# A change to a kernel

A Trainium2 kernel in raw Bass. Each change is traced through the code before it is run; then its result is given, and at the end why.

## The inputs

From the reference program:

~~~python
kernel_name = 'mk_seq_postln_d1_jaxref_r4_a786d5'
_drawn_inputs = setup_inputs
def setup_inputs(seed: int=0):
    np.random.seed(seed)
    _w = jnp.asarray
    def _L0_attn_setup():
        import jax, jax.numpy as jnp
        import numpy as np
        B, N, E, H = (2, 512, 256, 16)
        D = E // H
        LN_EPS = 1e-05
        key = jax.random.key(seed)
        k1, k2 = jax.random.split(key)
        x = jax.random.normal(k1, (B, N, E), dtype=jnp.float32)
        gamma = jnp.ones((E,), dtype=jnp.float32)
        beta = jnp.zeros((E,), dtype=jnp.float32)
        w_qkv = jax.random.normal(k2, (3 * E, E), dtype=jnp.float32) * E ** (-0.5)
        return {'x': x, 'gamma': gamma, 'beta': beta, 'w_qkv': w_qkv}
    _L0_attn_in = _L0_attn_setup()
    def _L0_ffn_setup():
        import jax, jax.numpy as jnp
        import numpy as np
        D_IN, D_HID = (256, 1024)
        def _ternary(key, shape):
            return jax.random.randint(key, shape, -1, 2).astype(jnp.float32)
        def _tlin(x, w, s):
            return jnp.einsum('bsi,oi->bso', x, w) * s
        key = jax.random.key(seed)
        ks = jax.random.split(key, 12)
        inv = lambda fan: 1.0 / np.sqrt(fan).astype(np.float32)
        return {'x': jax.random.normal(ks[0], (4, 512, D_IN), dtype=jnp.float32), 'w1_w': _ternary(ks[1], (D_HID, D_IN)), 'w1_s': jax.random.uniform(ks[2], (D_HID,), dtype=jnp.float32) * inv(D_IN), 'w2_w': _ternary(ks[3], (D_HID, D_IN)), 'w2_s': jax.random.uniform(ks[4], (D_HID,), dtype=jnp.float32) * inv(D_IN), 'h1_w': _ternary(ks[5], (D_HID, D_HID)), 'h1_s': jax.random.uniform(ks[6], (D_HID,), dtype=jnp.float32) * inv(D_HID), 'h2_w': _ternary(ks[7], (D_HID, D_HID)), 'h2_s': jax.random.uniform(ks[8], (D_HID,), dtype=jnp.float32) * inv(D_HID), 'w3_w': _ternary(ks[9], (D_IN, D_HID)), 'w3_s': jax.random.uniform(ks[10], (D_IN,), dtype=jnp.float32) * inv(D_HID)}
    _L0_ffn_in = _L0_ffn_setup()
    _d = {'L0_attn_x': _L0_attn_in['x'], 'L0_attn_gamma': _L0_attn_in['gamma'], 'L0_attn_beta': _L0_attn_in['beta'], 'L0_attn_w_qkv': _L0_attn_in['w_qkv'], 'L0_ffn_w1_w': _L0_ffn_in['w1_w'], 'L0_ffn_w1_s': _L0_ffn_in['w1_s'], 'L0_ffn_w2_w': _L0_ffn_in['w2_w'], 'L0_ffn_w2_s': _L0_ffn_in['w2_s'], 'L0_ffn_h1_w': _L0_ffn_in['h1_w'], 'L0_ffn_h1_s': _L0_ffn_in['h1_s'], 'L0_ffn_h2_w': _L0_ffn_in['h2_w'], 'L0_ffn_h2_s': _L0_ffn_in['h2_s'], 'L0_ffn_w3_w': _L0_ffn_in['w3_w'], 'L0_ffn_w3_s': _L0_ffn_in['w3_s']}
    _x0 = _d['L0_attn_x']
    _d['L0_attn_x'] = jax.random.normal(jax.random.fold_in(jax.random.key(seed), 1), (1, 4096, 256), dtype=_x0.dtype)
    del _x0
    return _d
def setup_inputs(seed=0):
    import zlib
    import numpy as np
    out = dict(_drawn_inputs(seed))
    spreads = {'L0_attn_gamma': (1.0, 0.2), 'L0_attn_beta': (0.0, 0.1)}
    factors = {'L0_ffn_w1_w': 8.0,
     'L0_ffn_w1_s': 8.0,
     'L0_ffn_w2_w': 8.0,
     'L0_ffn_w2_s': 8.0,
     'L0_ffn_h1_w': 8.0,
     'L0_ffn_h1_s': 8.0,
     'L0_ffn_h2_w': 8.0,
     'L0_ffn_h2_s': 8.0,
     'L0_ffn_w3_w': 8.0,
     'L0_ffn_w3_s': 8.0}
    for name, (base, spread) in spreads.items():
        noise = np.random.default_rng([zlib.crc32(name.encode()), seed]).standard_normal(out[name].shape)
        drawn = base * np.exp(spread * noise) if base else spread * noise
        out[name] = jnp.asarray(drawn.astype(out[name].dtype))
    for name, factor in factors.items():
        out[name] = (out[name] * factor).astype(out[name].dtype)
    return out
~~~

## The kernel

This version passes the check below. Parts that the changes do not touch are left out, as marked.

~~~python
import concourse.bass as bass
from concourse import mybir
from contextlib import ExitStack
fp32 = mybir.dt.float32
fp32r = mybir.dt.float32r
bf16 = mybir.dt.bfloat16
ALU = mybir.AluOpType
ACT = mybir.ActivationFunctionType
AX = mybir.AxisListType
S, E, H, FF = 4096, 256, 16, 1024
D = E // H
P = 128
EC, FC = E // P, FF // P
QB = 512
NJ = S // QB
TI = QB // P
G, GH = 4, 4
GE = GH * D
EPS = 1e-5
MASK = -1e30
VW = 32
ROWS = 4 * D
MROW = P - 2
NST, NMX, NPB = 3, 3, 2
AV_AFTER = 3
NQ = 4
def tiles_of(j):
    return TI * (j + 1)
TBASE = [sum(tiles_of(i) for i in range(j)) for j in range(NJ + 1)]
NT = TBASE[NJ]
MBASE = [sum(GH * TI * (i + 1) for i in range(j)) for j in range(NJ + 1)]
NM = MBASE[NJ]
def max_unit(j, n):
    h, rest = divmod(n, TI * (j + 1))
    i, c = divmod(rest, j + 1)
    return h, i, c, QB if c < j else P * (i + 1)
def attention_steps():
    ahead = [(j, n) for j in range(1, NJ) for n in range(MBASE[j + 1] - MBASE[j])]
    plan, at = {}, 0
    for j in range(NJ):
        T = tiles_of(j)
        goal = min(len(ahead), sum(1 for b, _ in ahead if b <= j + 1) + LEAD[j])
        begin, stop = at, T - 1 if T > 4 else T
        for t in range(T):
            upto = begin + (goal - begin) * min(t + 1, stop) // stop
            plan[j, t] = ahead[at:upto]
            at = upto
    assert at == len(ahead)
    return plan
LEAD = [0, 8, 12, 16, 20, 24, 0, 0]
PLAN = attention_steps()
LAST_UNIT = [MBASE[j + 1] - MBASE[j] - 1 for j in range(NJ)]
PREP = {(j, 1): j + 2 for j in range(NJ - 2)}
def misc_uses():
    uses = []
    for j in range(NJ):
        for t in range(tiles_of(j)):
            if t == 0 and j > 0:
                uses.append(("acc", j - 1))
            if (j, t) in PREP:
                uses += [("qk", PREP[j, t]), ("v", PREP[j, t])]
            uses += [("max", b) for b, n in PLAN[j, t] if n == LAST_UNIT[b]]
    return uses + [("acc", NJ - 1)]
MISC_USES = [("qk", 0), ("v", 0), ("qk", 1), ("v", 1), ("max", 0)] + misc_uses()
def block_kernel(nc, x, gamma, beta, wqkv, w1, s1, w2, s2, h1w, h1s, h2w, h2s, w3, s3, out):
    with ExitStack() as ctx:
        def sb(name, shape, dt=fp32):
            return ctx.enter_context(nc.sbuf_tensor(name, shape, dt))
        xres = sb("xres", [P, S // P, E])
        ident = sb("ident", [P, P])
        eps = sb("eps", [P, 1])
        banks = [ctx.enter_context(nc.psum_tensor(f"bank{i}", [P, 512], fp32)) for i in range(8)]
        with ExitStack() as own:
            def sba(name, shape, dt=fp32):
                return own.enter_context(nc.sbuf_tensor(name, shape, dt))
            xnT = sba("xnT", [P, EC, S])
            KS = sba("KS", [P, GH, S], fp32r)
            QS = sba("QS", [P, NQ, GH, QB], fp32r)
            V = sba("V", [P, S // P, GH, VW])
            qscale = sba("qscale", [P, 1])
            mask = sba("mask", [P, P], bf16)
            ident16 = sba("ident16", [P, P], bf16)
            normalise(nc, x, gamma, beta, xres, ident, eps, xnT, KS, QS, V, qscale, mask, ident16, banks)
            attend(nc, wqkv, xres, ident, xnT, KS, QS, V, qscale, mask, ident16, banks)
        feed_forward(nc, w1, s1, w2, s2, h1w, h1s, h2w, h2s, w3, s3, out, xres, ident, eps, banks)
def clear(nc, sems):
    for s in sems:
        nc.gpsimd.sem_clear(s)
    nc.all_engine_barrier()
def normalise(nc, x, gamma, beta, xres, ident, eps, xnT, KS, QS, V, qscale, mask, ident16, banks):
    with ExitStack() as ctx:
        def sem(name):
            return ctx.enter_context(nc.semaphore(name))
        def sb(name, shape, dt=fp32):
            return ctx.enter_context(nc.sbuf_tensor(name, shape, dt))
# ... lines 96 to 104 left out
        consts = sem("consts")
# ... lines 106 to 114 left out
        def _(sp):
            sp.dma_start(gb[:, 0, :], gamma).then_inc(const_load, 16)
            sp.dma_start(gb[:, 1, :], beta).then_inc(const_load, 16)
            for c in range(NJ):
                sp.dma_start(xres[:, TI * c:TI * (c + 1), :],
                             x[0, QB * c:QB * (c + 1), :].rearrange("(t p) e -> p t e", p=P)).then_inc(x_load[c], 16)
        @block.gpsimd
        def _(pool):
            pool.memset(ident[:, :], 0.0).then_inc(zeroed, 1)
            pool.memset(mask[:, :], 0.0).then_inc(zeroed, 1)
            pool.memset(eps[:, :], EPS).then_inc(consts, 1)
            pool.memset(qscale[:, :], float(D) ** -0.5).then_inc(zeroed, 1)
            pool.wait_ge(zeroed, 3)
            pool.affine_select(out=ident[:, :], in_=ident[:, :], compare_op=ALU.not_equal, fill=1.0, base=0,
                               pattern=[[-1, P]], channel_multiplier=1).then_inc(consts, 1)
            pool.affine_select(out=mask[:, :], in_=mask[:, :], compare_op=ALU.is_ge, fill=MASK, base=0,
                               pattern=[[-1, P]], channel_multiplier=1).then_inc(consts, 1)
            pool.affine_select(out=qscale[:, :], in_=qscale[:, :], compare_op=ALU.is_gt, fill=1.0, base=GE,
                               pattern=[[0, 1]], channel_multiplier=-1).then_inc(consts, 1)
            pool.memset(V[:, :, :, :], 0.0).then_inc(zeroed, 1)
            pool.wait_ge(zeroed, 4)
            pool.memset(V[:, :, :, D:D + 1], 1.0).then_inc(consts, 1)
            pool.wait_ge(consts, 5)
            pool.memset(KS[ROWS:P, :, :].bitcast(fp32), 0.0).then_inc(zeroed, 1)
            pool.wait_ge(zeroed, 5)
            pool.memset(QS[ROWS:P, :, :, :].bitcast(fp32), 0.0).then_inc(zeroed, 1)
            pool.wait_ge(zeroed, 6)
            low = KS[P - 32:P, :, :]
            pool.affine_select(out=low, in_=low.bitcast(fp32), compare_op=ALU.is_gt, fill=1.0, base=MROW - (P - 32),
                               pattern=[[0, GH], [0, S]], channel_multiplier=-1).then_inc(consts, 1)
        @block.scalar
        def _(act):
            act.wait_ge(const_load, 32)
            def deviation(c):
                act.wait_ge(stat_done, 2 * TI * (c + 1))
                act.activation(std[:, :, :], mv[:, :, 1:2], ACT.Sqrt, bias=eps[:, :]).then_inc(std_done, 1)
            act.wait_ge(consts, 6)
            deviation(0)
            for c in range(NJ):
                if c < NJ - 1:
                    deviation(c + 1)
                for f in range(EC):
                    act.wait_ge(xnt_ready, EC * c + f + 1)
                    act.activation(xnT[:, f, QB * c:QB * (c + 1)], banks[(EC * c + f) % 4][:, :], ACT.Identity,
                                   scale=gb[:, 0, f:f + 1], bias=gb[:, 1, f:f + 1]).then_inc(xnt_done, 1)
        @block.vector
        def _(dve):
            for c in range(NJ):
                base = 2 * TI * c
                dve.wait_ge(x_load[c], 16)
                for i in range(TI):
                    dve.bn_stats(stats[:, i, :], xres[:, TI * c + i, :]).then_inc(stat_done, 1)
                dve.wait_ge(stat_done, base + TI)
                for i in range(TI):
                    dve.bn_aggr(mv[:, i, :], stats[:, i, :]).then_inc(stat_done, 1)
                dve.wait_ge(std_done, c + 1)
                dve.reciprocal(rstd[:, :, :], std[:, :, :]).then_inc(rstd_done, 1)
                dve.wait_ge(rstd_done, c + 1)
                if c >= 2:
                    dve.wait_ge(xnt_ready, EC * (c - 1))
                for i in range(TI):
                    dve.tensor_scalar(xn[:, c % 2, i, :], xres[:, TI * c + i, :], mv[:, i, 0:1], rstd[:, i, :],
                                      ALU.subtract, ALU.mult).then_inc(xn_done, 1)
            dve.wait_ge(consts, 6)
            dve.tensor_copy(ident16[:, :], ident[:, :]).then_inc(cast_done, 1)
        @block.tensor
        def _(pe):
            pe.wait_ge(consts, 6)
            for c in range(NJ):
                pe.wait_ge(xn_done, TI * (c + 1))
                for f in range(EC):
                    n = EC * c + f
                    if n >= 4:
                        pe.wait_ge(xnt_done, n - 3)
                    for i in range(TI):
                        last = pe.transpose(banks[n % 4][:, P * i:P * (i + 1)],
                                            xn[:, c % 2, i, P * f:P * (f + 1)], ident[:, :])
                    last.then_inc(xnt_ready, 1)
def attend(nc, wqkv, xres, ident, xnT, KS, QS, V, qscale, mask, ident16, banks):
    with ExitStack() as ctx:
        sems = []
        def sem(name):
            sems.append(ctx.enter_context(nc.semaphore(name)))
            return sems[-1]
        def sb(name, shape, dt=fp32):
            return ctx.enter_context(nc.sbuf_tensor(name, shape, dt))
        PR = sb("PR", [P, NPB, GH, QB])
        wg = sb("wg", [P, EC, 3 * GE])
        qk_hi = sb("qk_hi", [P, QB], fp32r)
        qk_lo = sb("qk_lo", [P, QB], fp32r)
# ... lines 205 to 211 left out
        ST, MX, ACC, MISC = banks[0:NST], banks[NST:NST + NMX], banks[6], banks[7]
        wg_load = sem("wg_load")
        qk_ready = sem("qk_ready")
        hi_done = sem("hi_done")
        lo_done = sem("lo_done")
        stacked = sem("stacked")
        v_ready = sem("v_ready")
        v_done = sem("v_done")
        mx_ready = sem("mx_ready")
        mx_done = sem("mx_done")
        rowmax_done = sem("rowmax_done")
        mneg_hi = sem("mneg_hi")
        mneg_done = sem("mneg_done")
        mt_ready = sem("mt_ready")
        mrow_done = sem("mrow_done")
        max_stacked = sem("max_stacked")
# ... lines 228 to 236 left out
        def st_count(j, t, h):
            return GH * (TBASE[j] + t) + h + 1
        def st_bank(j, t, h):
            return ST[(st_count(j, t, h) - 1) % NST]
        def tile_count(j, t):
            return TBASE[j] + t + 1
        def stages(j, t):
            return PREP.get((j, t)), PLAN[j, t]
        def program(g):
            block = ctx_g.enter_context(nc.Block())
            @block.sync
            def _(sp):
                sp.dma_start(wg[:, :, :], wqkv[bass.ds(g, 1), :, :].rearrange("o p (c f) -> p (o c) f", c=EC))\
                  .then_inc(wg_load, 16)
                def stack(j, part, rows_q, rows_k):
                    for r in rows_q:
                        for h in range(GH):
                            sp.dma_start(QS[r * D:(r + 1) * D, j % NQ, h, :].bitcast(fp32),
                                         part[h * D:(h + 1) * D, :].bitcast(fp32)).then_inc(stacked, 16)
                    for r in rows_k:
                        for h in range(GH):
                            sp.dma_start(KS[r * D:(r + 1) * D, h, QB * j:QB * (j + 1)].bitcast(fp32),
                                         part[GE + h * D:GE + (h + 1) * D, :].bitcast(fp32)).then_inc(stacked, 16)
                def stack_block(j):
                    sp.wait_ge(hi_done, j + 1)
                    stack(j, qk_hi, (0, 2), (0, 1))
                    sp.wait_ge(lo_done, j + 1)
                    stack(j, qk_lo, (1, 3), (2, 3))
                def stack_max(j):
                    sp.wait_ge(mrow_done, j + 1)
                    for part in range(2):
                        sp.dma_start(QS[MROW + part:MROW + part + 1, j % NQ, :, :].bitcast(fp32),
                                     mrow[part * GH * TI:(part + 1) * GH * TI, :].bitcast(fp32)).then_inc(max_stacked, 16)
                stack_block(0)
                stack_block(1)
                stack_max(0)
                for j in range(NJ):
                    for t in range(tiles_of(j)):
                        prepared, units = stages(j, t)
                        if prepared:
                            stack_block(prepared)
                        for b, n in units:
                            if n == LAST_UNIT[b]:
                                stack_max(b)
            @block.gpsimd
            def _(pool):
                for j in range(NJ):
                    for i in range(TI):
                        t = TI * j + i
                        pool.wait_ge(exp_done, st_count(j, t, GH - 1))
                        diag = PR[:, t % NPB, :, P * i:P * (i + 1)]
                        pool.affine_select(out=diag, in_=diag, compare_op=ALU.is_ge, fill=0.0, base=0,
                                           pattern=[[0, GH], [1, P]], channel_multiplier=-1).then_inc(masked, 1)
            @block.scalar
            def _(act):
                def prepare(j):
                    act.wait_ge(qk_ready, j + 1)
                    if j >= 1:
                        act.wait_ge(stacked, 16 * 32 * j)
                    act.activation(qk_hi[:, :], MISC[:, :], ACT.Copy, scale=qscale[:, :]).then_inc(hi_done, 1)
                    act.wait_ge(v_ready, j + 1)
                    act.activation(V[:, TI * j:TI * (j + 1), :, 0:D],
                                   MISC[:, 0:TI * GE].rearrange("p (i h d) -> p i h d", i=TI, h=GH),
                                   ACT.Copy).then_inc(v_done, 1)
                def copy_max(j):
                    act.wait_ge(mt_ready, j + 1)
                    if j >= 1:
                        act.wait_ge(max_stacked, 32 * j)
                    act.activation(mrow[:, :], MISC[0:2 * GH * TI, 0:P], ACT.Copy).then_inc(mrow_done, 1)
                def copy_acc(j):
                    act.wait_ge(av_done, tile_count(j, tiles_of(j) - 1))
                    if j >= 1:
                        act.wait_ge(at_ready, j)
                    act.activation(acc_sb[:, :], ACC[:, :], ACT.Copy).then_inc(acc_done, 1)
                prepare(0)
                prepare(1)
                copy_max(0)
                for j in range(NJ):
                    for t in range(tiles_of(j)):
                        prepared, units = stages(j, t)
                        off = max(0, P * (t - TI * j))
                        for h in range(GH):
                            act.wait_ge(st_ready, st_count(j, t, h))
                            if h == 0 and tile_count(j, t) > NPB:
                                act.wait_ge(av_done, tile_count(j, t) - NPB)
                            act.activation(PR[:, t % NPB, h, off:QB], st_bank(j, t, h)[:, off:QB], ACT.Exp)\
                               .then_inc(exp_done, 1)
                        if prepared:
                            prepare(prepared)
                        for b, n in units:
                            if n == LAST_UNIT[b]:
                                copy_max(b)
                    copy_acc(j)
            @block.vector
            def _(dve):
                def split(j):
                    dve.wait_ge(hi_done, j + 1)
                    if j >= 1:
                        dve.wait_ge(stacked, 16 * 32 * j)
                    dve.scalar_tensor_tensor(out=qk_lo[:, :], in0=MISC[:, :], scalar=qscale[:, :],
                                             in1=qk_hi[:, :].bitcast(fp32), op0=ALU.mult, op1=ALU.subtract)\
                       .then_inc(lo_done, 1)
                def maximum(j, n):
                    h, i, c, width = max_unit(j, n)
                    v = MBASE[j] + n
                    dve.wait_ge(mx_ready, v + 1)
                    dve.reduce_max(pm[:, h * TI + i, c:c + 1], MX[v % NMX][:, 0:width], AX.X).then_inc(mx_done, 1)
                def row_maximum(j):
                    dve.wait_ge(mx_done, MBASE[j + 1])
                    dve.tensor_reduce(rowmax[:, :], pm[:, :, 0:j + 1], axis=AX.X, op=ALU.max).then_inc(rowmax_done, 1)
                    dve.wait_ge(rowmax_done, j + 1)
                    if j >= 1:
                        dve.wait_ge(mt_ready, j)
                    dve.tensor_scalar(mneg[:, 0, :], rowmax[:, :], -1.0, None, ALU.mult).then_inc(mneg_hi, 1)
                    dve.wait_ge(mneg_hi, j + 1)
                    dve.scalar_tensor_tensor(out=mneg[:, 1, :], in0=rowmax[:, :], scalar=-1.0,
                                             in1=mneg[:, 0, :].bitcast(fp32), op0=ALU.mult, op1=ALU.subtract)\
                       .then_inc(mneg_done, 1)
                def attention_out(j):
                    dve.wait_ge(at_ready, j + 1)
                    sums = MISC[:, :].rearrange("p (i h w) -> p i h w", i=TI, h=GH)
                    dve.reciprocal(recip[:, :, :, :], sums[:, :, :, D:D + 1]).then_inc(recip_done, 1)
                    dve.wait_ge(recip_done, j + 1)
                    dve.tensor_tensor(attn[:, :, :, :], sums[:, :, :, 0:D],
                                      recip[:, :, :, :].broadcast_to([P, TI, GH, D]), ALU.mult).then_inc(attn_done, 1)
                    dve.wait_ge(attn_done, j + 1)
                    own = xres[:, TI * j:TI * (j + 1), bass.ds(g * GE, GE)]
                    dve.tensor_tensor(own, own, attn[:, :, :, :].rearrange("p i h d -> p i (h d)"), ALU.add)\
                       .then_inc(res_done, 1)
                split(0)
                split(1)
                for n in range(LAST_UNIT[0] + 1):
                    maximum(0, n)
                row_maximum(0)
                for j in range(NJ):
                    for t in range(tiles_of(j)):
                        prepared, units = stages(j, t)
                        for b, n in units:
                            maximum(b, n)
                            if n == LAST_UNIT[b]:
                                row_maximum(b)
                        if t == 0 and j > 0:
                            attention_out(j - 1)
                        if prepared:
                            split(prepared)
                attention_out(NJ - 1)
            @block.tensor
            def _(pe):
                def misc_free(kind, j):
                    at = MISC_USES.index((kind, j))
                    if at == 0:
                        return
                    kind, j = MISC_USES[at - 1]
                    if kind == "qk":
                        pe.wait_ge(lo_done, j + 1)
                    if kind == "v":
                        pe.wait_ge(v_done, j + 1)
                    if kind == "max":
                        pe.wait_ge(mrow_done, j + 1)
                    if kind == "acc":
                        pe.wait_ge(attn_done, j + 1)
                def project(j):
                    misc_free("qk", j)
                    for c in range(EC):
                        last = pe.matmul(MISC[:, :], wg[:, c, 0:2 * GE], xnT[:, c, QB * j:QB * (j + 1)],
                                         start=(c == 0), stop=(c == EC - 1))
                    last.then_inc(qk_ready, 1)
                    misc_free("v", j)
                    for i in range(TI):
                        at = QB * j + P * i
                        for c in range(EC):
                            last = pe.matmul(MISC[:, GE * i:GE * (i + 1)], xnT[:, c, at:at + P],
                                             wg[:, c, 2 * GE:3 * GE], start=(c == 0), stop=(c == EC - 1))
                    last.then_inc(v_ready, 1)
                def maximum(j, n):
                    h, i, c, width = max_unit(j, n)
                    v = MBASE[j] + n
                    if n == 0:
                        pe.wait_ge(stacked, 16 * 32 * (j + 1))
                    if v >= NMX:
                        pe.wait_ge(mx_done, v - NMX + 1)
                    diagonal = c == j
                    last = pe.matmul(MX[v % NMX][:, 0:width], QS[0:MROW, j % NQ, h, P * i:P * (i + 1)],
                                     KS[0:MROW, h, QB * c:QB * c + width], start=True, stop=not diagonal)
                    if diagonal:
                        last = pe.matmul(MX[v % NMX][:, width - P:width], ident16[:, :], mask[:, :],
                                         start=False, stop=True)
                    last.then_inc(mx_ready, 1)
                def transpose_max(j):
                    misc_free("max", j)
                    pe.wait_ge(mneg_done, j + 1)
                    pe.transpose(MISC[0:2 * GH * TI, 0:P], mneg[:, :, :].rearrange("p a n -> p (a n)").bitcast(fp32),
                                 ident[:, :]).then_inc(mt_ready, 1)
                def score(j, t, h):
                    off = max(0, P * (t - TI * j))
                    if t == 0 and h == 0:
                        pe.wait_ge(max_stacked, 32 * (j + 1))
                    if st_count(j, t, h) > NST:
                        pe.wait_ge(exp_done, st_count(j, t, h) - NST)
                    pe.matmul(st_bank(j, t, h)[:, off:QB], KS[:, h, P * t:P * (t + 1)], QS[:, j % NQ, h, off:QB],
                              start=True, stop=True).then_inc(st_ready, 1)
                def product(j, t):
                    off = max(0, P * (t - TI * j))
                    if t == 0:
                        if j >= 1:
                            pe.wait_ge(acc_done, j)
                        pe.wait_ge(v_done, j + 1)
                    if t >= TI * j:
                        pe.wait_ge(masked, t + 1)
                    pe.wait_ge(exp_done, st_count(j, t, GH - 1))
                    for h in range(GH):
                        last = pe.matmul(ACC[VW * h:VW * (h + 1), off:QB], V[:, t, h, :], PR[:, t % NPB, h, off:QB],
                                         start=(t == 0), stop=(t == tiles_of(j) - 1))
                    last.then_inc(av_done, 1)
                def transpose_acc(j):
                    misc_free("acc", j)
                    pe.wait_ge(acc_done, j + 1)
                    for i in range(TI):
                        last = pe.transpose(MISC[:, P * i:P * (i + 1)], acc_sb[:, P * i:P * (i + 1)], ident[:, :])
                    last.then_inc(at_ready, 1)
                pe.wait_ge(wg_load, 16)
                project(0)
                project(1)
                for n in range(LAST_UNIT[0] + 1):
                    maximum(0, n)
                transpose_max(0)
                for j in range(NJ):
                    for t in range(tiles_of(j)):
                        prepared, units = stages(j, t)
                        for h in range(GH):
                            score(j, t, h)
                            for b, n in units[len(units) * h // GH:len(units) * (h + 1) // GH]:
                                maximum(b, n)
                            if h == AV_AFTER and t > 0:
                                product(j, t - 1)
                        if t == 0 and j > 0:
                            transpose_acc(j - 1)
                        if prepared:
                            project(prepared)
                        for b, n in units:
                            if n == LAST_UNIT[b]:
                                transpose_max(b)
                    product(j, tiles_of(j) - 1)
                transpose_acc(NJ - 1)
        with nc.Fori(0, G) as g:
            with ExitStack() as ctx_g:
                program(g)
            clear(nc, sems)
def feed_forward(nc, w1, s1, w2, s2, h1w, h1s, h2w, h2s, w3, s3, out, xres, ident, eps, banks):
    with ExitStack() as ctx:
        sems = []
        def sem(name, kept=False):
            s = ctx.enter_context(nc.semaphore(name))
            if not kept:
                sems.append(s)
            return s
        def sb(name, shape, dt=fp32):
            return ctx.enter_context(nc.sbuf_tensor(name, shape, dt))
# ... lines 495 to 515 left out
        NR = 6
        RING, TB = banks[0:NR], banks[6:8]
        NS, NY = 2 * TI, 3 * TI
# ... lines 519 to 541 left out
            def _(sp):
                for T in range(2):
                    sp.wait_ge(o_done, T + 1)
                    sp.dma_start(out_v[bass.ds(2 * b + T, 1), :, :, :].rearrange("o p t e -> p (o t) e"),
                                 o_sb[:, T, :, :]).then_inc(stored, 16)
                sp.wait_ge(stored, 32)
# ... lines 548 to 685 left out
            def _(sp):
                for v, s in enumerate((s1, s2, h1s, h2s)):
                    sp.dma_start(s_sb[:, v, :], s).then_inc(s_load, 16)
                sp.dma_start(s3_sb[:, :], s3.rearrange("(o e) -> o e", o=1).broadcast_to([P, E])).then_inc(s_load, 16)
                for n, (dst, src) in enumerate(((w1_sb, w1), (w2_sb, w2), (h1_sb, h1w), (h2_sb, h2w), (w3_sb, w3))):
                    sp.dma_start(dst[:, :, :], src.rearrange("(c p) f -> p c f", p=P)).then_inc(w_load[n], 16)
                sp.wait_ge(s_load, 16 * 5)
                for n in range(5):
                    sp.wait_ge(w_load[n], 16)
# ... lines 695 to 699 left out
_OUTS = [((1, S, E), "float32")]
def kernel(**inputs):
# ... lines 702 to 706 left out
    wqkv = _np.ascontiguousarray(w.transpose(1, 4, 3, 0, 2).reshape(G, P, EC * 3 * GE))
    def by_chunk(v):
        return _np.asarray(v).reshape(-1, P).T
# ... lines 710 to 720 left out
    for name, a in laid.items():
        a = _np.ascontiguousarray(a)
        arrays[f"in_{name}_dram"] = a
        args.append(nc.dram_tensor(f"in_{name}_dram", a.shape, _mybir.dt.from_np(a.dtype), kind="ExternalInput").ap())
    for i, (shape, dtype) in enumerate(_OUTS):
        args.append(nc.dram_tensor(f"out_{i}_dram", shape, _mybir.dt.from_np(_np.dtype(dtype)), kind="ExternalOutput").ap())
# ... lines 727 to 730 left out
~~~

## The check

Each version is built for the chip and then run in the instruction-level simulator with its race detector on. The run must end, and the outputs must be finite and agree with the reference within bounds. A version can fail by a data race, a semaphore race, a deadlock, NaN or inf, wrong values, a read of memory that it has not written, or a refusal by the build. The simulator fills memory that was never written with NaN and refuses most reads of bytes that still belong to an earlier tile. The race detector takes semaphore waits and drains, with what follows from them, as order. Queue order serves between TensorE's matmuls and transposes, except in the row-tile case below; on another engine it does not order a compute instruction's write after an earlier compute instruction's read, whatever the distance. It also counts as data races, when nothing orders them, two engines on one PSUM bank and 32-partition quadrant, reads included; two matmuls from different row tiles of one tiling mode into one bank and quadrant; and two Pool instructions in which different Q7 cores both read or both write the same 16 partitions, the cores being counted from each operand's start partition. A wait on an engine's compute instruction covers its earlier compute instructions. Most reads of SBUF or PSUM bytes last written under another tensor's name are refused, padding included.

## Change 1, to the kernel above

~~~diff
--- before.py
+++ after.py
@@ -34,34 +34,50 @@
     h, rest = divmod(n, TI * (j + 1))
     i, c = divmod(rest, j + 1)
     return h, i, c, QB if c < j else P * (i + 1)
-def attention_steps():
-    ahead = [(j, n) for j in range(1, NJ) for n in range(MBASE[j + 1] - MBASE[j])]
-    plan, at = {}, 0
-    for j in range(NJ):
-        T = tiles_of(j)
-        goal = min(len(ahead), sum(1 for b, _ in ahead if b <= j + 1) + LEAD[j])
-        begin, stop = at, T - 1 if T > 4 else T
-        for t in range(T):
-            upto = begin + (goal - begin) * min(t + 1, stop) // stop
-            plan[j, t] = ahead[at:upto]
-            at = upto
-    assert at == len(ahead)
-    return plan
+NEXT = NJ
+def units_of(J):
+    return GH * TI * (J % NJ + 1)
+class Plan:
+    def __init__(self, steps, preps, maxima, lead):
+        self.steps, self.preps, self.maxima = steps, preps, maxima
+        self.prep_at = {at: J for J, at in preps.items() if at}
+        self.base = {J: sum(units_of(i) for i in maxima if i < J) for J in maxima}
+        ahead = [(J, n) for J in maxima for n in range(units_of(J))]
+        self.units, at = {}, 0
+        for j in steps:
+            T = tiles_of(j)
+            goal = min(len(ahead), sum(1 for J, _ in ahead if J <= j + 1) + lead[j])
+            first = NEXT_MAX_AT if j == NJ - 1 else 0
+            begin, stop = at, T - 2 if T > 4 else T
+            for t in range(T):
+                upto = begin + (goal - begin) * max(0, min(t + 1, stop) - first) // (stop - first)
+                self.units[j, t] = ahead[at:upto]
+                at = upto
+        self.rest = ahead[at:]
+        self.misc = [(kind, J) for J in preps if not preps[J] for kind in ("qk", "v")]
+        if not steps:
+            self.misc += [("max", J) for J in maxima]
+        for j in steps:
+            for t in range(tiles_of(j)):
+                if t == 0 and j > 0:
+                    self.misc.append(("acc", j - 1))
+                if (j, t) in self.prep_at:
+                    self.misc += [("qk", self.prep_at[j, t]), ("v", self.prep_at[j, t])]
+                self.misc += [("max", J) for J, n in self.units[j, t] if n == units_of(J) - 1]
+        if steps:
+            self.misc.append(("acc", NJ - 1))
+    def prep_count(self, J):
+        return 1 + list(self.preps).index(J)
+    def max_count(self, J):
+        return 1 + self.maxima.index(J)
+    def stages(self, j, t):
+        return self.prep_at.get((j, t)), self.units[j, t]
 LEAD = [0, 8, 12, 16, 20, 24, 0, 0]
-PLAN = attention_steps()
-LAST_UNIT = [MBASE[j + 1] - MBASE[j] - 1 for j in range(NJ)]
-PREP = {(j, 1): j + 2 for j in range(NJ - 2)}
-def misc_uses():
-    uses = []
-    for j in range(NJ):
-        for t in range(tiles_of(j)):
-            if t == 0 and j > 0:
-                uses.append(("acc", j - 1))
-            if (j, t) in PREP:
-                uses += [("qk", PREP[j, t]), ("v", PREP[j, t])]
-            uses += [("max", b) for b, n in PLAN[j, t] if n == LAST_UNIT[b]]
-    return uses + [("acc", NJ - 1)]
-MISC_USES = [("qk", 0), ("v", 0), ("qk", 1), ("v", 1), ("max", 0)] + misc_uses()
+NEXT_MAX_AT = 14
+WITHIN = {J: (J - 2, 1) for J in range(2, NJ)}
+START = Plan([], {NEXT: None, NEXT + 1: None}, [NEXT], LEAD)
+GROUP = Plan(range(NJ), {**WITHIN, NEXT: (NJ - 1, 6), NEXT + 1: (NJ - 1, 10)}, list(range(1, NEXT + 1)), LEAD)
+LAST = Plan(range(NJ), WITHIN, list(range(1, NJ)), LEAD)
 def block_kernel(nc, x, gamma, beta, wqkv, w1, s1, w2, s2, h1w, h1s, h2w, h2s, w3, s3, out):
     with ExitStack() as ctx:
         def sb(name, shape, dt=fp32):
@@ -148,7 +164,7 @@
             def deviation(c):
                 act.wait_ge(stat_done, 2 * TI * (c + 1))
                 act.activation(std[:, :, :], mv[:, :, 1:2], ACT.Sqrt, bias=eps[:, :]).then_inc(std_done, 1)
-            act.wait_ge(consts, 6)
+            act.wait_ge(consts, 1)
             deviation(0)
             for c in range(NJ):
                 if c < NJ - 1:
@@ -175,11 +191,11 @@
                 for i in range(TI):
                     dve.tensor_scalar(xn[:, c % 2, i, :], xres[:, TI * c + i, :], mv[:, i, 0:1], rstd[:, i, :],
                                       ALU.subtract, ALU.mult).then_inc(xn_done, 1)
-            dve.wait_ge(consts, 6)
+            dve.wait_ge(consts, 2)
             dve.tensor_copy(ident16[:, :], ident[:, :]).then_inc(cast_done, 1)
         @block.tensor
         def _(pe):
-            pe.wait_ge(consts, 6)
+            pe.wait_ge(consts, 2)
             for c in range(NJ):
                 pe.wait_ge(xn_done, TI * (c + 1))
                 for f in range(EC):
@@ -240,14 +256,15 @@
             return ST[(st_count(j, t, h) - 1) % NST]
         def tile_count(j, t):
             return TBASE[j] + t + 1
-        def stages(j, t):
-            return PREP.get((j, t)), PLAN[j, t]
-        def program(g):
+        def program(g, plan):
             block = ctx_g.enter_context(nc.Block())
             @block.sync
             def _(sp):
-                sp.dma_start(wg[:, :, :], wqkv[bass.ds(g, 1), :, :].rearrange("o p (c f) -> p (o c) f", c=EC))\
-                  .then_inc(wg_load, 16)
+                def load_weights():
+                    if NJ - 1 in plan.preps:
+                        sp.wait_ge(v_ready, plan.prep_count(NJ - 1))
+                    sp.dma_start(wg[:, :, :], wqkv[bass.ds(g + 1, 1), :, :].rearrange("o p (c f) -> p (o c) f", c=EC))\
+                      .then_inc(wg_load, 16)
                 def stack(j, part, rows_q, rows_k):
                     for r in rows_q:
                         for h in range(GH):
@@ -257,30 +274,36 @@
                         for h in range(GH):
                             sp.dma_start(KS[r * D:(r + 1) * D, h, QB * j:QB * (j + 1)].bitcast(fp32),
                                          part[GE + h * D:GE + (h + 1) * D, :].bitcast(fp32)).then_inc(stacked, 16)
-                def stack_block(j):
-                    sp.wait_ge(hi_done, j + 1)
-                    stack(j, qk_hi, (0, 2), (0, 1))
-                    sp.wait_ge(lo_done, j + 1)
-                    stack(j, qk_lo, (1, 3), (2, 3))
-                def stack_max(j):
-                    sp.wait_ge(mrow_done, j + 1)
+                def stack_block(J):
+                    sp.wait_ge(hi_done, plan.prep_count(J))
+                    stack(J % NJ, qk_hi, (0, 2), (0, 1))
+                    sp.wait_ge(lo_done, plan.prep_count(J))
+                    stack(J % NJ, qk_lo, (1, 3), (2, 3))
+                def stack_max(J):
+                    j = J % NJ
+                    sp.wait_ge(mrow_done, plan.max_count(J))
                     for part in range(2):
                         sp.dma_start(QS[MROW + part:MROW + part + 1, j % NQ, :, :].bitcast(fp32),
                                      mrow[part * GH * TI:(part + 1) * GH * TI, :].bitcast(fp32)).then_inc(max_stacked, 16)
-                stack_block(0)
-                stack_block(1)
-                stack_max(0)
-                for j in range(NJ):
+                if not plan.steps:
+                    load_weights()
+                    for J in plan.preps:
+                        stack_block(J)
+                    for J in plan.maxima:
+                        stack_max(J)
+                for j in plan.steps:
                     for t in range(tiles_of(j)):
-                        prepared, units = stages(j, t)
+                        if (j, t) == (NJ - 2, 0) and NEXT in plan.preps:
+                            load_weights()
+                        prepared, units = plan.stages(j, t)
                         if prepared:
                             stack_block(prepared)
-                        for b, n in units:
-                            if n == LAST_UNIT[b]:
-                                stack_max(b)
+                        for J, n in units:
+                            if n == units_of(J) - 1:
+                                stack_max(J)
             @block.gpsimd
             def _(pool):
-                for j in range(NJ):
+                for j in plan.steps:
                     for i in range(TI):
                         t = TI * j + i
                         pool.wait_ge(exp_done, st_count(j, t, GH - 1))
@@ -289,31 +312,35 @@
                                            pattern=[[0, GH], [1, P]], channel_multiplier=-1).then_inc(masked, 1)
             @block.scalar
             def _(act):
-                def prepare(j):
-                    act.wait_ge(qk_ready, j + 1)
-                    if j >= 1:
-                        act.wait_ge(stacked, 16 * 32 * j)
+                def prepare(J):
+                    j, count = J % NJ, plan.prep_count(J)
+                    act.wait_ge(qk_ready, count)
+                    if count > 1:
+                        act.wait_ge(stacked, 16 * 32 * (count - 1))
                     act.activation(qk_hi[:, :], MISC[:, :], ACT.Copy, scale=qscale[:, :]).then_inc(hi_done, 1)
-                    act.wait_ge(v_ready, j + 1)
+                    act.wait_ge(v_ready, count)
                     act.activation(V[:, TI * j:TI * (j + 1), :, 0:D],
                                    MISC[:, 0:TI * GE].rearrange("p (i h d) -> p i h d", i=TI, h=GH),
                                    ACT.Copy).then_inc(v_done, 1)
-                def copy_max(j):
-                    act.wait_ge(mt_ready, j + 1)
-                    if j >= 1:
-                        act.wait_ge(max_stacked, 32 * j)
+                def copy_max(J):
+                    count = plan.max_count(J)
+                    act.wait_ge(mt_ready, count)
+                    if count > 1:
+                        act.wait_ge(max_stacked, 32 * (count - 1))
                     act.activation(mrow[:, :], MISC[0:2 * GH * TI, 0:P], ACT.Copy).then_inc(mrow_done, 1)
                 def copy_acc(j):
                     act.wait_ge(av_done, tile_count(j, tiles_of(j) - 1))
                     if j >= 1:
                         act.wait_ge(at_ready, j)
                     act.activation(acc_sb[:, :], ACC[:, :], ACT.Copy).then_inc(acc_done, 1)
-                prepare(0)
-                prepare(1)
-                copy_max(0)
-                for j in range(NJ):
+                if not plan.steps:
+                    for J in plan.preps:
+                        prepare(J)
+                    for J in plan.maxima:
+                        copy_max(J)
+                for j in plan.steps:
                     for t in range(tiles_of(j)):
-                        prepared, units = stages(j, t)
+                        prepared, units = plan.stages(j, t)
                         off = max(0, P * (t - TI * j))
                         for h in range(GH):
                             act.wait_ge(st_ready, st_count(j, t, h))
@@ -323,32 +350,34 @@
                                .then_inc(exp_done, 1)
                         if prepared:
                             prepare(prepared)
-                        for b, n in units:
-                            if n == LAST_UNIT[b]:
-                                copy_max(b)
+                        for J, n in units:
+                            if n == units_of(J) - 1:
+                                copy_max(J)
                     copy_acc(j)
             @block.vector
             def _(dve):
-                def split(j):
-                    dve.wait_ge(hi_done, j + 1)
-                    if j >= 1:
-                        dve.wait_ge(stacked, 16 * 32 * j)
+                def split(J):
+                    count = plan.prep_count(J)
+                    dve.wait_ge(hi_done, count)
+                    if count > 1:
+                        dve.wait_ge(stacked, 16 * 32 * (count - 1))
                     dve.scalar_tensor_tensor(out=qk_lo[:, :], in0=MISC[:, :], scalar=qscale[:, :],
                                              in1=qk_hi[:, :].bitcast(fp32), op0=ALU.mult, op1=ALU.subtract)\
                        .then_inc(lo_done, 1)
-                def maximum(j, n):
-                    h, i, c, width = max_unit(j, n)
-                    v = MBASE[j] + n
+                def maximum(J, n):
+                    h, i, c, width = max_unit(J % NJ, n)
+                    v = plan.base[J] + n
                     dve.wait_ge(mx_ready, v + 1)
                     dve.reduce_max(pm[:, h * TI + i, c:c + 1], MX[v % NMX][:, 0:width], AX.X).then_inc(mx_done, 1)
-                def row_maximum(j):
-                    dve.wait_ge(mx_done, MBASE[j + 1])
+                def row_maximum(J):
+                    j, count = J % NJ, plan.max_count(J)
+                    dve.wait_ge(mx_done, plan.base[J] + units_of(J))
                     dve.tensor_reduce(rowmax[:, :], pm[:, :, 0:j + 1], axis=AX.X, op=ALU.max).then_inc(rowmax_done, 1)
-                    dve.wait_ge(rowmax_done, j + 1)
-                    if j >= 1:
-                        dve.wait_ge(mt_ready, j)
+                    dve.wait_ge(rowmax_done, count)
+                    if count > 1:
+                        dve.wait_ge(mt_ready, count - 1)
                     dve.tensor_scalar(mneg[:, 0, :], rowmax[:, :], -1.0, None, ALU.mult).then_inc(mneg_hi, 1)
-                    dve.wait_ge(mneg_hi, j + 1)
+                    dve.wait_ge(mneg_hi, count)
                     dve.scalar_tensor_tensor(out=mneg[:, 1, :], in0=rowmax[:, :], scalar=-1.0,
                                              in1=mneg[:, 0, :].bitcast(fp32), op0=ALU.mult, op1=ALU.subtract)\
                        .then_inc(mneg_done, 1)
@@ -363,56 +392,63 @@
                     own = xres[:, TI * j:TI * (j + 1), bass.ds(g * GE, GE)]
                     dve.tensor_tensor(own, own, attn[:, :, :, :].rearrange("p i h d -> p i (h d)"), ALU.add)\
                        .then_inc(res_done, 1)
-                split(0)
-                split(1)
-                for n in range(LAST_UNIT[0] + 1):
-                    maximum(0, n)
-                row_maximum(0)
-                for j in range(NJ):
+                if not plan.steps:
+                    for J in plan.preps:
+                        split(J)
+                    for J, n in plan.rest:
+                        maximum(J, n)
+                    for J in plan.maxima:
+                        row_maximum(J)
+                for j in plan.steps:
                     for t in range(tiles_of(j)):
-                        prepared, units = stages(j, t)
-                        for b, n in units:
-                            maximum(b, n)
-                            if n == LAST_UNIT[b]:
-                                row_maximum(b)
+                        prepared, units = plan.stages(j, t)
+                        for J, n in units:
+                            maximum(J, n)
+                            if n == units_of(J) - 1:
+                                row_maximum(J)
                         if t == 0 and j > 0:
                             attention_out(j - 1)
                         if prepared:
                             split(prepared)
-                attention_out(NJ - 1)
+                if plan.steps:
+                    attention_out(NJ - 1)
             @block.tensor
             def _(pe):
                 def misc_free(kind, j):
-                    at = MISC_USES.index((kind, j))
+                    at = plan.misc.index((kind, j))
                     if at == 0:
                         return
-                    kind, j = MISC_USES[at - 1]
+                    kind, j = plan.misc[at - 1]
                     if kind == "qk":
-                        pe.wait_ge(lo_done, j + 1)
+                        pe.wait_ge(lo_done, plan.prep_count(j))
                     if kind == "v":
-                        pe.wait_ge(v_done, j + 1)
+                        pe.wait_ge(v_done, plan.prep_count(j))
                     if kind == "max":
-                        pe.wait_ge(mrow_done, j + 1)
+                        pe.wait_ge(mrow_done, plan.max_count(j))
                     if kind == "acc":
                         pe.wait_ge(attn_done, j + 1)
-                def project(j):
-                    misc_free("qk", j)
+                def project(J):
+                    j = J % NJ
+                    if J == NEXT:
+                        pe.wait_ge(wg_load, 16)
+                    misc_free("qk", J)
                     for c in range(EC):
                         last = pe.matmul(MISC[:, :], wg[:, c, 0:2 * GE], xnT[:, c, QB * j:QB * (j + 1)],
                                          start=(c == 0), stop=(c == EC - 1))
                     last.then_inc(qk_ready, 1)
-                    misc_free("v", j)
+                    misc_free("v", J)
                     for i in range(TI):
                         at = QB * j + P * i
                         for c in range(EC):
                             last = pe.matmul(MISC[:, GE * i:GE * (i + 1)], xnT[:, c, at:at + P],
                                              wg[:, c, 2 * GE:3 * GE], start=(c == 0), stop=(c == EC - 1))
                     last.then_inc(v_ready, 1)
-                def maximum(j, n):
+                def maximum(J, n):
+                    j = J % NJ
                     h, i, c, width = max_unit(j, n)
-                    v = MBASE[j] + n
-                    if n == 0:
-                        pe.wait_ge(stacked, 16 * 32 * (j + 1))
+                    v = plan.base[J] + n
+                    if n == 0 and J in plan.preps:
+                        pe.wait_ge(stacked, 16 * 32 * plan.prep_count(J))
                     if v >= NMX:
                         pe.wait_ge(mx_done, v - NMX + 1)
                     diagonal = c == j
@@ -422,15 +458,15 @@
                         last = pe.matmul(MX[v % NMX][:, width - P:width], ident16[:, :], mask[:, :],
                                          start=False, stop=True)
                     last.then_inc(mx_ready, 1)
-                def transpose_max(j):
-                    misc_free("max", j)
-                    pe.wait_ge(mneg_done, j + 1)
+                def transpose_max(J):
+                    misc_free("max", J)
+                    pe.wait_ge(mneg_done, plan.max_count(J))
                     pe.transpose(MISC[0:2 * GH * TI, 0:P], mneg[:, :, :].rearrange("p a n -> p (a n)").bitcast(fp32),
                                  ident[:, :]).then_inc(mt_ready, 1)
                 def score(j, t, h):
                     off = max(0, P * (t - TI * j))
-                    if t == 0 and h == 0:
-                        pe.wait_ge(max_stacked, 32 * (j + 1))
+                    if t == 0 and h == 0 and j in plan.maxima:
+                        pe.wait_ge(max_stacked, 32 * plan.max_count(j))
                     if st_count(j, t, h) > NST:
                         pe.wait_ge(exp_done, st_count(j, t, h) - NST)
                     pe.matmul(st_bank(j, t, h)[:, off:QB], KS[:, h, P * t:P * (t + 1)], QS[:, j % NQ, h, off:QB],
@@ -440,7 +476,8 @@
                     if t == 0:
                         if j >= 1:
                             pe.wait_ge(acc_done, j)
-                        pe.wait_ge(v_done, j + 1)
+                        if j in plan.preps:
+                            pe.wait_ge(v_done, plan.prep_count(j))
                     if t >= TI * j:
                         pe.wait_ge(masked, t + 1)
                     pe.wait_ge(exp_done, st_count(j, t, GH - 1))
@@ -454,34 +491,41 @@
                     for i in range(TI):
                         last = pe.transpose(MISC[:, P * i:P * (i + 1)], acc_sb[:, P * i:P * (i + 1)], ident[:, :])
                     last.then_inc(at_ready, 1)
-                pe.wait_ge(wg_load, 16)
-                project(0)
-                project(1)
-                for n in range(LAST_UNIT[0] + 1):
-                    maximum(0, n)
-                transpose_max(0)
-                for j in range(NJ):
+                if not plan.steps:
+                    for J in plan.preps:
+                        project(J)
+                    for J, n in plan.rest:
+                        maximum(J, n)
+                    for J in plan.maxima:
+                        transpose_max(J)
+                for j in plan.steps:
                     for t in range(tiles_of(j)):
-                        prepared, units = stages(j, t)
+                        prepared, units = plan.stages(j, t)
                         for h in range(GH):
                             score(j, t, h)
-                            for b, n in units[len(units) * h // GH:len(units) * (h + 1) // GH]:
-                                maximum(b, n)
+                            for J, n in units[len(units) * h // GH:len(units) * (h + 1) // GH]:
+                                maximum(J, n)
                             if h == AV_AFTER and t > 0:
                                 product(j, t - 1)
                         if t == 0 and j > 0:
                             transpose_acc(j - 1)
                         if prepared:
                             project(prepared)
-                        for b, n in units:
-                            if n == LAST_UNIT[b]:
-                                transpose_max(b)
+                        for J, n in units:
+                            if n == units_of(J) - 1:
+                                transpose_max(J)
                     product(j, tiles_of(j) - 1)
-                transpose_acc(NJ - 1)
-        with nc.Fori(0, G) as g:
+                if plan.steps:
+                    transpose_acc(NJ - 1)
+        with ExitStack() as ctx_g:
+            program(-1, START)
+        clear(nc, sems)
+        with nc.Fori(0, G - 1) as g:
             with ExitStack() as ctx_g:
-                program(g)
+                program(g, GROUP)
             clear(nc, sems)
+        with ExitStack() as ctx_g:
+            program(G - 1, LAST)
 def feed_forward(nc, w1, s1, w2, s2, h1w, h1s, h2w, h2s, w3, s3, out, xres, ident, eps, banks):
     with ExitStack() as ctx:
         sems = []
~~~

### Trace

1. The diff, in order.
- Plan objects START, GROUP and LAST replace PLAN, PREP and MISC_USES. Block numbers 8 and 9 mean blocks 0 and 1 of the next group.
- `normalise`: the `consts` waits go from 6 to 1 (act) and 2 (dve, pe).
- sync: the `wg` load moves, indexed `g + 1`; `stack_block`/`stack_max` take counts from the plan (`stacked`, `max_stacked`, QS, KS, `mrow`).
- scalar and vector: the same renumbering for `qk_hi`, V, `mrow`, `qk_lo`, `pm`, `mneg`.
- tensor: the waits on `stacked`, `max_stacked` and `v_done` become conditional on `plan.preps` or `plan.maxima`.
- Driver: START, `clear`, a loop of three GROUPs each with `clear`, then LAST without one.

2. `consts` waits. Pool's first `consts` increment is the `eps` memset, and the second is the `ident` select, issued after `zeroed` reaches 3. Thus 1 covers `eps` and 2 covers `ident`. ACT reads `eps`; PE reads `ident`; DVE copies `ident`. Pool's later writes to `mask`, `qscale`, V, KS and QS now cross the block end with no explicit wait. The DVE copy into `ident16` already crossed it with only `cast_done`, for which no wait is printed, and `res_done` likewise has none. Compute work is therefore ordered by the block's end in the passing version, which covers these writes too.

3. Schedule numbers. START: preps {8: count 1, 9: count 2}, maxima [8], 16 units in `rest`. `misc` is qk8, v8, qk9, v9, max8, matching PE's issue order. GROUP: preps 2..7 count 1..6, then 8 and 9 count 7 and 8; maxima 1..8. At j=0 the goal is 32 units, all of J=1. At j=6 it includes all J<=7. At j=7 only J=8 remains: first=14, stop=30, 16 units, one per tile from t=14 to t=29. Nothing is left over. LAST ends with J=7, and at j=7 `goal - begin` is 0.

4. Does block 8 overwrite live KS, QS or V? `project(8)` comes at (7,6), after scores for t=0..6 and `product(7,5)`. KS block 0 serves tiles 0..3, and the J=7 maxima ended in j=6. V tiles 0..3 are consumed. `qk_hi` is written after `qk_ready`, and the stacking DMAs follow `hi_done`, so PE's earlier reads are ordered. At (7,10) block 9 replaces tiles 4..7, consumed by t=9. QS slots 0 and 1 last held blocks 4 and 5, done by j=7. No overlap here.

5. `wg`. GROUP's load waits `v_ready` >= 6, when block 7's projections have finished, and `project(8)` waits `wg_load` 16. START issues group 0's load (`g + 1` = 0) and its `project(8)` waits the same. GROUP passes 1..3 for g=0..2. This part closes.

6. Who waits for the last DMAs of a program? In START the SP queue runs
`stack_block(8)`, `stack_block(9)`, `stack_max(8)`.
Each stack_block has 16 QS and 16 KS DMAs at +16 each, so 512; `stacked` goes to 1024. `max_stacked` goes to 32.
- `prepare(9)` and `split(9)` wait `stacked` >= 512.
- `maximum(8, 0)` waits `16 * 32 * plan.prep_count(8)` = 512.
- No line in START waits for 1024.
- `score` is the only waiter for the last `max_stacked` value, but `plan.steps` is empty, and `copy_max(8)` has count 1, so it skips its wait.
Thus 32 DMAs of block 9 and the two of `stack_max(8)` have no waiter in START.

7. Can the block's end stand in for that? Step 2 used it for compute instructions. For DMA the Trainium skill's DMA page says the issuing sequencer hands the copy on, and only the full completion increment says that the data has landed, roughly 2 µs after issue. A drain of SP covers the issuing, not the landing. The kernel's own lines agree: `sp.wait_ge(stored, 32)` and `sp.wait_ge(w_load[n], 16)` sit at the end of sync programs in `feed_forward`. In the version before the change, every `stacked` count was met by `maximum(7, 0)` (4096) and every `max_stacked` count by `score(7, 0, 0)` (256), so no DMA was open at `clear`.

8. What follows START. `clear(nc, sems)` has Pool run `nc.gpsimd.sem_clear(s)` on `stacked` and `max_stacked`, then a barrier. The two `stack_max` DMAs are SP's last issues, so their +32 may arrive before or after the clear of `max_stacked`; likewise the second 512 on `stacked`. Neither increment is ordered with the clear. A late arrival leaves `max_stacked` at up to 32 as GROUP starts. There `score(1, 0, 0)` waits 32 * max_count(1) = 32, which the leftover can meet without block 1's own row; `copy_max(2)` waits on the same value.

9. The data behind those DMAs. In GROUP `score(0, 0, 0)` reads QS slot 0 across all 128 partitions, including MROW rows 126 and 127. Its condition `j in plan.maxima` is false for 0, so nothing waits for `stack_max(8)`. `maximum(1, 0)` reads QS slot 1 and KS block 1; `J in plan.preps` is false for 1, so the missing 512 is not waited for either. Also, `copy_max(1)` rewrites `mrow` and `prepare(2)` rewrites `qk_hi` with count 1 and no wait, while the old DMAs may still read them. These are data races, lying after the clear.

10. The end of each GROUP pass repeats this: `stacked` reaches 4096 while the last waits are 3584 (`prepare(9)`, `maximum(8, 0)`), and `max_stacked` reaches 256 while `copy_max(8)` waits 224. `stack_max(8)` is issued at about t=29 with two tiles left, which gives time but no order. LAST closes its own DMAs through `maximum(7, 0)` and `score(7, 0, 0)`. Its missing `clear` does not by itself create a fault: `normalise` likewise ends with its semaphores raised and no printed clear.

11. Weighing. Two faults share one cause: the waits for the handed-over DMAs were made conditional and no other wait replaces them before the program ends. First on the machine's path is the clear of `stacked` and `max_stacked` after START, not ordered with pending increments, on every schedule as far as order is concerned. The unordered reads of QS and KS in GROUP come next. The forecast is a semaphore race at the clear, with a data race as the runner-up.

Verdict before the run: it fails with a semaphore race (chance of passing: 8 in 100).

### Result

The version failed with a semaphore race.

~~~text
SemaphoreRace: Pool (I-620) clears semaphore 122:stacked from 1024 to 0 but is not ordered after these increments of it, which may then land after it:
  SP (I-429) (incremented it to 528)
  SP (I-430) (incremented it to 544)
  SP (I-431) (incremented it to 560)
  SP (I-432) (incremented it to 576)
  SP (I-433) (incremented it to 592)
  SP (I-434) (incremented it to 608)
  SP (I-435) (incremented it to 624)
  SP (I-436) (incremented it to 640)
~~~

## Trying a fix

Steps 6 and 8 found this fault: START raises `stacked` to 1024, its last wait is 512, so SP's increments to 528 through 640, where the message stops listing, race Pool's clear. `max_stacked` and every GROUP pass share it. SP must wait for both full counts.

~~~diff
--- before.py
+++ after.py
@@ -302,4 +302,6 @@
                             if n == units_of(J) - 1:
                                 stack_max(J)
+                sp.wait_ge(stacked, 16 * 32 * len(plan.preps))
+                sp.wait_ge(max_stacked, 32 * len(plan.maxima))
             @block.gpsimd
             def _(pool):
~~~

SP ends with waits for 1024 and 32 in START, 4096 and 256 in each GROUP, 3072 and 224 in LAST. Each equals what that program issues, so none can starve, and no engine needs SP afterwards. The clears and the next program's reads of QS and KS and writes of `mrow` and `qk_hi` then follow landed DMAs. The remaining risk is a fault so far hidden in GROUP, or after LAST, which has no clear. Chance of passing: 87 in 100.

The patched version passed the check.

The run confirms that waits for both full counts at the end of SP's program clear the reported race. It does not show which of the two waits was needed, and the patched version was not run on a chip. This cures the fault and keeps the moved schedule. It gives up letting the last stacking DMAs of START and GROUP land past the block's end. In LAST the waits repeat counts that PE already awaits.

## Why change 1 failed

The message's rule decides: an increment that a clear is meant to wipe must be ordered before that clear. The Trainium skill's DMA page adds that only the full completion count shows that the data has landed. Before the change, `maximum(7, 0)` waited for 4096 and `score(7, 0, 0)` for 256, so no stacking DMA was open at the clear. A chip is exposed too: a late completion could leave a stale count, and the next program could read QS or KS early. Neither was run.

The trace in hindsight. Step 6 decided it. Its counts hold, as do those of step 10.

One detail of step 9 is false: `max_unit(1, 0)` gives c = 0, so `maximum(1, 0)` reads KS block 0, whose 512 START had awaited; KS block 1 is first read by `maximum(1, 1)`. The step's point stands, since `maximum(1, 0)` does read QS slot 1 with no wait for block 9's stacking.

The first result settles step 7's question: the block's end does not order SP's DMA completions before Pool's clear. The `max_stacked` half (step 8) and the data races of step 9 are not named by the message; the patched version closes both through its waits at the end of the sync program. Step 2 rested on the block's end ordering compute work, which the printed code does not show; the patched version passes with those lowered `consts` waits.

To carry over. When work is moved so that one program starts it and a later one consumes it, with a semaphore clear between, recount for each DMA semaphore the last value raised against the last value awaited before the clear.
